# A change to a kernel

A Trainium2 kernel in raw Bass. Each change is traced through the code before it is run; then its result is given, and at the end why.

## The inputs

The reference program's inputs, by name, type and shape:

~~~text
x: float32 [6250, 128]
src: int32 [200000]
dst: int32 [200000]
edge_attr_128: float32 [200000, 128]
L0_gnn_W: float32 [128, 128]
L0_gnn_att_src: float32 [4, 32]
L0_gnn_att_dst: float32 [4, 32]
L0_gnn_bias: float32 [128]
L1_gnn_We: float32 [128, 128]
L1_gnn_be: float32 [128]
L1_gnn_W1: float32 [256, 128]
L1_gnn_b1: float32 [128]
L1_gnn_W2: float32 [128, 128]
L1_gnn_b2: float32 [128]
~~~

## The kernel

This version passes the check below. Parts that the changes do not touch are left out, as marked.

~~~python
import concourse.bass as bass
from concourse import mybir
from contextlib import ExitStack
FP32 = mybir.dt.float32
INT32 = mybir.dt.int32
BF16 = mybir.dt.bfloat16
ALU = mybir.AluOpType
ACT = mybir.ActivationFunctionType
AX = mybir.AxisListType
N = 6250
E = 200000
C = 128
H = 4
F = C // H
SLOPE = 0.2
EPS = 1e-5
NP = 125
NT = N // NP
SPLIT = 112
J = 18
GE = 128 * J
NG = -(-E // GE)
LAST = E - GE
DUP = NG * GE - E
DUP_P, DUP_J = DUP // J, DUP % J
FULL = (NG - 3) // 2
assert 0 < DUP < GE and NG % 2 == 1 and NG % 3 == 0 and NP * NT == N
NQ = NT // 2
assert NT % 2 == 0 and NQ % 2 == 1
X_CHUNKS = ((0, 10), (10, 30), (30, NT))
TAB_CHUNKS = 5
assert NQ % TAB_CHUNKS == 0
WIN = 128
TOP = N - WIN
NPAD = N + 150
BIG = 1e30
FAR = 1e6
NX = 48
assert NX >= N // WIN and NX % 2 == 0
DUMMY = N
TAB = C + H + 1
TW = TAB + H
ROW = 144
NK = 3
DL = H + NK * H // 2
QN = 3
QUART = J // QN
FIN = 18
MAGIC = 0x5f3759df
ST = TAB + C
NB = -(-N // 128)
WN = 7
WD = 96
KW = NB * WN
HP = 7
NPARTS = 7
PLACE = (WD - WN) * HP
OFF = KW // 2
KE = KW + KW % 2
CW = 50
LASTW = N - (NB - 1) * 128
NCH = -(-E // 128)
NEND = NCH - (NG - 1) * J
OW = J + 2
RT = -(-NCH // 128)
CPAD = RT * 128
assert (RT - 1) * 128 < NG * J <= CPAD <= GE and RT <= 16
FARHI = 1 << 20
PROW = 4480
assert NB < CW and OFF <= 256 and NB % 3 == 1 and NB * 128 <= NPAD and GE == J * 128
assert NPARTS * HP == NB
Y_LOAD = (32, 35, 41, 53)
EARLY = len(Y_LOAD)
JOB0 = 39
JOBS = 45
assert JOBS % 3 == 0
SPANS = ((0, 2, False), (2, 32, True), (32, 46, False), (46, 52, True), (52, 58, False), (58, 82, True),
         (82, NG, False))
FILL = (10, 14)
def parts_of(g):
    return sum(1 for at in Y_LOAD if g >= at + 3) if JOB0 <= g < JOB0 + JOBS else 0
assert all(lo % 2 == 0 and (not loop or hi % 2 == 0) for lo, hi, loop in SPANS)
for _lo, _hi, _loop in SPANS:
    assert not _loop or len({(parts_of(g - 1), parts_of(g), parts_of(g + 1)) for g in range(_lo, _hi)}) == 1
def gnn_kernel(nc, x, src, dst, attr, W, att_src, att_dst, bias0, We, be, W1, b1, W2, b2, out):
    ctx = ExitStack()
    with ctx:
        def sb(name, shape, dt=FP32):
            return ctx.enter_context(nc.sbuf_tensor(name, shape, dt))
        def sem(name):
            return ctx.enter_context(nc.semaphore(name))
        def dram(name, shape, dt=FP32):
            return nc.dram_tensor(name, shape, dt, kind="Internal").ap()
        table0 = dram("table0", [N, ROW])
        table1 = dram("table1", [N, C])
        dlogit = dram("dlogit", [NPAD, DL])
        peak = dram("peak", [NPAD, H])
        sums0 = dram("sums0", [NPAD, ST])
        sums1 = dram("sums1", [NPAD, C])
        resid = dram("resid", [N, C])
        adj = dram("adj", [NPARTS, 128, NPAD, HP], BF16)
        zpart = dram("zpart", [JOBS * 128, C])
        rel = dram("rel", [NG * J, 128], BF16)
        pro = sb("pro", [128, PROW])
        taken = [0]
        def shared(shape, dt=FP32):
            width = 1
            for n_ in shape[1:]:
                width *= n_
            words = width // 2 if dt == BF16 else width
            flat_ = pro[0:shape[0], taken[0]:taken[0] + words]
            taken[0] += words
            assert taken[0] <= PROW
            if dt == BF16:
                flat_ = flat_.bitcast(BF16)
            if len(shape) == 3:
                flat_ = flat_.rearrange("p (a c) -> p a c", c=shape[2])
            return flat_
        xsb = sb("xsb", [128, NT * C])
        xs = xsb[:, :].rearrange("p (t c) -> p t c", c=C)
        unit = shared([128, TW])
        tabb = sb("tabb", [128, NT * ROW])
        tab = tabb[:, :].rearrange("p (t c) -> p t c", c=ROW)
        SELW = J * WIN
        BIGW = 2 * J * ROW + 2 * J * C + 2 * SELW
        assert BIGW >= NT * ST
        big = sb("big", [128, BIGW])
        V = [big[:, b * J * ROW:(b + 1) * J * ROW].rearrange("p (j c) -> p j c", c=ROW) for b in range(2)]
        o = 2 * J * ROW
        AT = [big[:, o + b * J * C:o + (b + 1) * J * C].rearrange("p (j c) -> p j c", c=C) for b in range(2)]
        o += 2 * J * C
        SEL = [big[:, o + b * SELW:o + (b + 1) * SELW].rearrange("p (j w) -> p j w", w=WIN)
# ... lines 133 to 138 left out
        times = [big[:, o + 576 + i * 128:o + 704 + i * 128] for i in range(3)]
        assert 2 * CPAD + 960 <= 2 * SELW and 3 * CPAD <= 2 * J * ROW
        rowi = [big[:, i * CPAD:(i + 1) * CPAD].bitcast(INT32).rearrange("p (t e) -> p t e", e=128) for i in range(3)]
        srow, drow, hirow = rowi
        ADW = NB * 128 // 2
        AEW = NB * WD // 2
        assert 2 * ADW <= NT * C
        adjE = [xsb[:, b * AEW:(b + 1) * AEW].bitcast(BF16).rearrange("p (q x) -> p q x", q=NPARTS) for b in range(2)]
        BLK = HP * C
        PARTW = BLK // 2
        YPW = HP * NK * C // 2
# ... lines 150 to 154 left out
        Y1 = CA0 + J * CW // 2
        assert Y1 >= ADW and Y1 + BLK + YPW + C <= NT * ROW and 2 * AEW + YPW <= NT * C
        assert EARLY * PARTW + 2 * YPW <= PROW
        def split_rows(tile, at):
            return tile[:, at:at + YPW].bitcast(BF16).rearrange("p (h c) -> p h c", c=NK * C)
        def block_rows(tile, at, parts_):
            return tile[:, at:at + parts_ * PARTW].bitcast(BF16).rearrange("p (q x) -> p q x", q=parts_)
        stage_y = tabb[:, Y1:Y1 + BLK].rearrange("p (h c) -> p h c", c=C)
        zp = tabb[:, Y1 + BLK + YPW:Y1 + BLK + YPW + C]
# ... lines 164 to 170 left out
        T2 = late * (YPW + BLK)
        assert T2 + ADW <= BIGW and ADW <= NT * C - YPW
        tailA = [block_rows(xsb, 0, NPARTS), block_rows(tabb, 0, NPARTS), block_rows(big, T2, NPARTS)]
        winT = [a.rearrange("p q (d h) -> p q d h", h=HP) for a in tailA]
# ... lines 175 to 179 left out
        dsti = selb[:, 0:NG * J].bitcast(INT32).rearrange("p (g j) -> p g j", j=J)
        assert NG * J <= J * WIN
        relT = selT[:, 0:RT * 128].rearrange("p (t e) -> p t e", e=128)
        ranko = sb("ranko", [128, 1])
# ... lines 184 to 212 left out
        before = sb("before", [128, NG])
# ... lines 214 to 272 left out
        SH = DL + NK * H // 2
# ... lines 274 to 296 left out
        def bank(name):
            return ctx.enter_context(nc.psum_tensor(name, [128, 512], FP32))
# ... lines 299 to 317 left out
        def chunk_bank(c):
            return pab[0 if c == J - 1 else c % 3]
        pay = [pv[0], pv[1], pt[1]]
        relP = [pt[1][:, :].bitcast(BF16), pv[1][:, :].bitcast(BF16)]
        wps = pm[:, 400:400 + H * J].rearrange("p (j c) -> p j c", c=H)
        S = {}
        def s(name):
            if name not in S:
                S[name] = sem(name)
            return S[name]
        names = """x_in0 x_in1 x_in2 idx_dst consts_in prep pool_c unit_z iota_p pad_z pad_out rank_b w_t w_tc
            beb_done stats chain ln_a ln_sq ln_b h_ready h_tr h_trc h_mm h_ev split_dd d_f pmasks shifted
# ... lines 330 to 332 left out
            thru_c cont_b log_b pre1_b tailT_b tails_b cback_b carry_b pre2_b pkl_b pk_b mg_b mgs_b mnew_b nu_b
            sh_b fd_b fold_b sttr stcp look lks_b w_b wp_b vw_b am_b vm_b ms_b merged rel_tr rel_c rel_out rel_in selt_b oh_b ab_mm ab_ev adj_out
            fin x1_f nmr_f h_f ftr_f ht_f ym_f y_f xb_f xb_out y_out sum_in y_ready tab1_done tab1_out
            yl3 ys0 ysr ys1 ys2 adj0 adj1 adj2 mo_f ay_f l_f z_load z_add z_store xr_load zt_f
# ... lines 337 to 340 left out
        def nodes(ap, width_from, width_to):
            return ap[0:N, width_from:width_to].rearrange("(p t) c -> p t c", t=NT)
        def after(eng, sm, n, lag=0):
            if isinstance(n, int) and n - lag < 0:
                return
            eng.wait_ge(sm, n + (1 - lag))
        def after_dma(eng, sm, count):
            if isinstance(count, int) and count <= 0:
                return
            eng.wait_ge(sm, count * 16)
        def pairs(eng, body, count):
            for b in range(2):
                body(b, b, 0)
            with eng.Fori(1, count) as it:
                for b in range(2):
                    body(it * 2 + b, b, it)
        def groups(eng, body):
            pairs(eng, body, NG // 2)
            body(NG - 1, 0, NG // 2)
        def triples(eng, body, count):
            for k in range(3):
                body(k, k, 0)
            with eng.Fori(1, count) as it:
                for k in range(3):
                    body(it * 3 + k, k, it)
        def stage(eng, body):
            for lo, hi, loop in SPANS:
                if loop:
                    with eng.Fori(lo // 2, hi // 2) as it:
                        for b in range(2):
                            body(it * 2 + b, b, it, lo + b)
                else:
                    for n in range(lo, hi):
                        body(n, n % 2, n // 2, n)
        PAST = (NG // 2 + NX // 2 + 1, NG // 2 + NX // 2)
        def uncovered(eng):
            eng.wait_ge(s("ext_done"), 6)
            return eng.value_load(extn[0:1, 0:1], min_val=0, max_val=N)
        def extra_pairs(eng, body):
            with eng.Fori(NG // 2, NG // 2 + NX // 2) as it:
                for b in (1, 0):
                    body(it * 2 + (2 - b), b, it + (1 - b))
        def extra(eng, what, n, most):
            return eng.value_load(extrow[what][0:1, bass.DynSlice(n - NG, 1)], min_val=0, max_val=most)
        @block.sync
        def _(sp):
# ... lines 387 to 450 left out
            def load_places_of(n, b, it, start):
                after_dma(sp, s(f"gat{b}"), it * J)
                sp.sem_inc(s("turn"), 1)
                sp.dma_start(idx[b][:, :], src[bass.DynSlice(start, GE)].rearrange("(p j) -> p j", j=J))\
                    .then_inc(s(f"idx{b}"), 16)
            def load_attributes(n, b, start):
                after(sp, s("am_b"), n, 2)
                sp.dma_start(AT[b], attr[bass.DynSlice(start, GE), :].rearrange("(p j) c -> p j c", j=J))\
                    .then_inc(s(f"attr{b}"), 16)
            def load_edges(n, b, it, start):
                load_places_of(n, b, it, start)
                load_attributes(n, b, start)
# ... lines 463 to 482 left out
            def load_peak(n, b, base):
                after_dma(sp, s("m_store"), n)
                sp.dma_start(newold[b][:, 1, :], peak[bass.DynSlice(base, WIN), :]).then_inc(s("st_load"), 16)
                sp.dma_start(node[b][:, 0:DL], dlogit[bass.DynSlice(base, WIN), :]).then_inc(s("st_load"), 16)
            def load_rows(n):
                after(sp, s("look"), n, 1)
                sp.dma_start(selT, rel[bass.DynSlice(n * J, J), :].rearrange("(a j) e -> a (j e)", a=1)
                             .to_broadcast([128, GE])).then_inc(s("rel_in"), 16)
            def store_peak(n, b, base):
                after(sp, s("mnew_b"), n)
                sp.dma_start(peak[bass.DynSlice(base, WIN), :], newold[b][:, 0, :]).then_inc(s("m_store"), 16)
            def load_sums(n, base, is_extra=False):
                after_dma(sp, s("s_store"), n)
                if not is_extra:
                    after(sp, s("ftr_f"), n, 1)
                sp.dma_start(state[:, :], sums0[bass.DynSlice(base, WIN), :]).then_inc(s("s_load"), 16)
                if not is_extra:
                    after(sp, s("x1_f"), n, 1)
                    sp.dma_start(fxw[:, :], x[bass.DynSlice(base, WIN), :]).then_inc(s("xw_load"), 16)
            def store_sums(n, base):
                after(sp, s("merged"), n)
                sp.dma_start(sums0[bass.DynSlice(base, WIN), :], state[:, :]).then_inc(s("s_store"), 16)
            def store_residual(n, base):
                after_dma(sp, s("xb_out"), n)
                after(sp, s("xb_f"), n)
                sp.dma_start(resid[bass.DynSlice(base, WIN), :], fxb[:, :]).then_inc(s("xb_out"), 16)
            def store_projected(n, base):
                sp.wait_ge(s("y_out"), n * 16 + 16)
                after(sp, s("y_f"), n)
                sp.dma_start(sums1[bass.DynSlice(base, WIN), :], fy[:, :]).then_inc(s("y_out"), 16)
            def store_adjacency(n, b, like=0):
                head = sp.value_load(heads[0:1, bass.DynSlice(n, 1)], min_val=0, max_val=N - 1)
                sp.wait_ge(s("ab_ev"), n * J + (NEND if isinstance(n, int) and n == NG - 1 else J))
                after_dma(sp, s("adj_out"), n)
                if parts_of(like + 1):
                    sp.sem_inc(s("turn"), 1)
                    sp.wait_ge(s("aw_in"), n * 16 + (48 - JOB0 * 16))
                sp.dma_start(adj[:, :, bass.DynSlice(head, WD), :].rearrange("q l d h -> l q (d h)"), adjE[b])\
                    .then_inc(s("adj_out"), 16)
            def load_y(c):
                sp.dma_start(yf[c], sums1[c * HP * 128:(c + 1) * HP * 128, :].rearrange("(h l) c -> l h c", l=128))\
                    .then_inc(s(f"yl{max(c, EARLY - 1)}"), 16)
            def load_early_y(like):
                if like in Y_LOAD:
                    c = Y_LOAD.index(like)
                    after(sp, s("ys2"), c, 1)
                    sp.wait_ge(s("y_out"), like * 16)
                    load_y(c)
                    sp.wait_ge(s(f"yl{EARLY - 1}"), c * 16 + 16)
            def load_job(n, like):
                parts_ = parts_of(like + 1)
                if parts_:
                    sp.wait_ge(s("adj_out"), n * 16 - 16)
                    sp.sem_inc(s("turn"), 1)
                    after(sp, s("jb_mm"), n + 1 - JOB0, 1)
                    sp.sem_inc(s("turn"), 1)
                    at = n * 128 + (128 - JOB0 * 128)
                    sp.dma_start(jobA[:, 0:parts_, :], adj[0:parts_, :, bass.DynSlice(at, 128), :]
                                 .rearrange("q l d h -> l q (d h)")).then_inc(s("aw_in"), 16)
            def store_job(n, like):
                if parts_of(like):
                    after(sp, s("jb_ev"), n - JOB0)
                    sp.sem_inc(s("turn"), 1)
                    at = n * 128 - JOB0 * 128
                    sp.dma_start(zpart[bass.DynSlice(at, 128), :], zp).then_inc(s("zp_out"), 16)
            sp.wait_ge(s("rel_c"), 3)
            sp.dma_start(rel[0:full, :].rearrange("(t r) e -> r t e", r=128), relT[:, 0:RT - 1, :])\
# ... lines 550 to 556 left out
            def base_of(g):
                return sp.value_load(basei[0:1, bass.DynSlice(g, 1)], min_val=0, max_val=TOP)
            def item(n, b, it, like):
                base = base_of(n)
# ... lines 561 to 571 left out
                ahead = None
                if not isinstance(n, int) or n + 2 < NG - 1:
                    ahead = (n + 2) * GE
                elif n + 2 == NG - 1:
# ... lines 576 to 601 left out
            def load_adjacency(w):
                p0 = parts_of(w + JOB0)
                sp.dma_start(tailA[w % 3][:, p0:, :], adj[p0:, :, w * 128:w * 128 + 128, :]
                             .rearrange("q l d h -> l q (d h)")).then_inc(s(f"adj{w % 3}"), 16)
            def load_z(w):
                sp.dma_start(state[:, 0:C], sums1[w * 128:w * 128 + 128, :]).then_inc(s("z_load"), 16)
                if w < JOBS:
                    sp.dma_start(state[:, C:2 * C], zpart[w * 128:w * 128 + 128, :]).then_inc(s("zp_load"), 16)
            def load_residual(w):
                rows = LASTW if w == NB - 1 else 128
                sp.dma_start(fxw[0:rows, :], resid[w * 128:w * 128 + rows, :]).then_inc(s("xr_load"), 16)
# ... lines 613 to 636 left out
            def load_idx(n, b, it, start):
                sp.wait_ge(s(f"gat{b}"), (it + PAST[b]) * (16 * J))
                sp.sem_inc(s("turn"), 1)
                sp.dma_start(idx2[b][:, :], src[bass.DynSlice(start, GE)].rearrange("(p j) -> p j", j=J))\
                    .then_inc(s(f"idx{b}"), 16)
            def extra_item(n, b, it):
                load_edges(n, b, it, extra(sp, 2, n, LAST))
                base = extra(sp, 1, n, N)
                load_peak(n, b, base)
                store_peak(n, b, base)
                load_sums(n, base, True)
                store_sums(n, base)
                sp.wait_ge(s("s_store"), n * 16 + 16)
                sp.sem_inc(s("turn"), 1)
            def sum_again(n, base):
                sp.wait_ge(s("z_store"), n * 16 + 16)
                sp.dma_start(state[:, 0:C], sums1[bass.DynSlice(base, WIN), :]).then_inc(s("z_load"), 16)
                after(sp, s("z_add"), n + NB)
                sp.dma_start(sums1[bass.DynSlice(base, WIN), :], state[:, 0:C]).then_inc(s("z_store"), 16)
                sp.wait_ge(s("z_store"), n * 16 + 32)
                sp.sem_inc(s("turn"), 1)
            def again_item2(n, b, it):
                load_idx(n, b, it, n * GE if not isinstance(n, int) or n < NG - 1 else LAST)
                sum_again(n, base_of(n))
            def extra_item2(n, b, it):
                load_idx(n, b, it, extra(sp, 2, n, LAST))
                sum_again(n, extra(sp, 1, n, N))
# ... lines 664 to 769 left out
            def gather(b, it, rows, table, index, gat, ix, n=None):
                pool.wait_ge(s(f"{ix}{b}"), it * 16 + 16)
                pool.sem_inc(s("turn"), 1)
                for j in range(J):
                    if n is not None and j % QUART == 0 and not (isinstance(n, int) and n < 2):
                        pool.wait_ge(s("vm_b"), n * QN + (j // QUART + 1 - 2 * QN))
                        pool.sem_inc(s("turn"), 1)
                    pool.indirect_dma_start(
                        out=V[b][:, j, 0:rows], out_offset=None, in_=table,
                        in_offset=bass.IndirectOffsetOnAxis(ap=index[b][:, j:j + 1], axis=0))\
                        .then_inc(s(f"{gat}{b}"), 16)
            pool.wait_ge(s("tab0_out"), 32 * TAB_CHUNKS)
            def item(n, b, it):
                gather(b, it, ROW, table0, idx, "gat", "idx", n)
            def extra_item(n, b, it):
                gather(b, it, ROW, table0, idx, "gat", "idx", n)
            pool.wait_ge(s("row_tr"), RT)
            groups(pool, item)
            def first_item2(n, b, it):
                pool.wait_ge(s("ay_f"), n + (NB - 1))
                gather(b, it + PAST[b], C, table1, idx2, "gat", "idx")
# ... lines 791 to 803 left out
        def _(act):
            def a(out_, in_, func, name, **kw):
                return nc.scalar.activation(out_, in_, func, **kw).then_inc(s(name), 1)
            act.wait_ge(s("pad_z"), 1)
            a(iotap, iotaf[:, :], ACT.Copy, "iota_p")
# ... lines 809 to 821 left out
            def standard_deviation(k):
                act.wait_ge(s("ln_a"), k)
                a(lnw[0:NP, 1, :], lnw[0:NP, 0, :], ACT.Sqrt, "ln_sq", bias=epsc[0:NP, 0:1])
            def normalise(t, b, i):
                return nc.scalar.activation(
                    hb[b][0:NP, i, :], xs[0:NP, bass.DynSlice(t, 1), :].rearrange("p a c -> p (a c)"),
                    ACT.Relu, scale=rstd[0:NP, bass.DynSlice(t, 1)], bias=nmr[0:NP, bass.DynSlice(t, 1)])
            standard_deviation(1)
            act.wait_ge(s("ln_b"), 1)
            def node0(q, b, it):
                after(act, s("h_tr"), q, 2)
                for i in range(2):
                    ins = normalise(q * 2 + i, b, i)
                ins.then_inc(s("h_ready"), 1)
            pairs(act, node0, NQ // 2)
            node0(NQ - 1, 0, NQ // 2)
            def pair_row(t):
                half = (pm, pt[0])[t % 2]
                act.wait_ge(s("row_tr"), t + 1)
                for i, to in enumerate((keyp, lop, keycp)):
                    a(to[:, t * 256:(t + 1) * 256].rearrange("p (c e) -> p c e", e=2),
                      half[:, i * 128:(i + 1) * 128].rearrange("p (c e) -> p c e", e=1).to_broadcast([128, 128, 2]),
                      ACT.Copy, "row_key", bias=float(-OFF))
            act.wait_ge(s("offs_b"), 3)
            for t in range(RT):
                pair_row(t)
            for i, lo, hi, rows in ((0, 0, 8, 128), (1, 8, RT - 1, 128), (1, RT - 1, RT, NG * J - (RT - 1) * 128)):
                act.wait_ge(s("rel_tr"), i + 1)
                a(relT[0:rows, lo:hi, :], relP[i][0:rows, (lo - 8 * i) * 128:(hi - 8 * i) * 128]
                  .rearrange("p (t e) -> p t e", e=128), ACT.Copy, "rel_c")
            def normalise_window(m):
                after(act, s("nmr_f"), m)
                a(fh[:, :], fx[:, :], ACT.Relu, "h_f", scale=fy0[:, 0:1], bias=fnm[:, 0:1])
            def evacuate_window(m):
                after(act, s("ftr_f"), m)
                a(fhT[:, :], finT, ACT.Copy, "ht_f")
            def load_places(n, lo, hi):
                _, at = nc.values_load_multi_w_load_instructions(
                    offs[0:1, bass.DynSlice(n * OW + lo, hi - lo)], engines=[mybir.EngineType.Activation], min_val=0,
                    max_val=PLACE, skip_runtime_bounds_check_because="each is clipped to these bounds where it is made")
                return at
            def keep_adjacency(n, b, lo, hi):
                if isinstance(n, int) and n == NG - 1:
                    hi = min(hi, NEND)
                at = load_places(n, lo, hi) if lo < hi else []
                for c in range(lo, hi):
                    act.wait_ge(s("ab_mm"), n * J + (c + 1))
                    if not (isinstance(n, int) and n == 0 and c == 0):
                        act.wait_ge(s("ab_ev"), n * J + c)
                    a(adjE[b][:, :, bass.DynSlice(at[c - lo], WN * HP)],
                      chunk_bank(c).rearrange("p (q x) -> p q x", q=NPARTS), ACT.Copy, "ab_ev")
            def y_part(c, k):
                if k == 0:
                    act.wait_ge(s(f"yl{max(c, EARLY - 1)}"), 16 * (c + 1) if c < EARLY else 16)
                    a(yt[c][:, :, 0:C], yf[c], ACT.Copy, "ys0")
                else:
                    after(act, s("ysr"), c)
                    a(yt[c][:, :, C:2 * C], yf[c], ACT.Copy, "ys1")
            def item(n, b, it, like=0, is_extra=False):
                finish_before = not is_extra and not (isinstance(n, int) and n == 0)
                after(act, s("thruT_b"), n)
                if not (isinstance(n, int) and n == 0):
                    act.wait_ge(s("tails_b"), n)
                a(thruT[:, :], thruP, ACT.Copy, "thru_c")
                if finish_before:
                    keep_adjacency(n - 1, 1 - b, 15, 18)
                after(act, s("sel_b"), n)
                if not (isinstance(n, int) and n < 2):
                    act.wait_ge(s("vm_b"), n * QN - QN)
                after(act, s("am_b"), n, 2)
                a(SEL[b], selH, ACT.Copy, "selc_b")
                if not is_extra:
                    after_dma(act, s("adj_out"), n - 1)
                    keep_adjacency(n, b, 0, 3)
                else:
                    after(act, s("look"), n, 1)
                    for r in range(3):
                        act.wait_ge(s("sttr"), n * 3 + (r + 1 - 3 * NG))
                        a(selT[:, r * 768:(r + 1) * 768], ptH[:, 0:768], ACT.Copy, "stcp")
                after(act, s("fd_b"), n)
                a(fold[b][:, :], fd[:, :], ACT.Exp, "fold_b")
                if finish_before:
                    normalise_window(n - 1)
                if not is_extra:
                    keep_adjacency(n, b, 3, 6)
                if like - 2 in Y_LOAD:
                    y_part(Y_LOAD.index(like - 2), 1)
                act.wait_ge(s("lks_b"), n * 5 + 5)
                a(wps, lre[:, :, :], ACT.Exp, "wp_b")
                a(V[b][:, :, C:C + H], lre[:, :, :], ACT.Exp, "w_b")
                if finish_before:
                    evacuate_window(n - 1)
# ... lines 914 to 928 left out
            def item2(w, k, it):
                rows = LASTW if isinstance(w, int) and w == NB - 1 else 128
                after(act, s("zt_f"), w)
                a(fhT[:, 0:rows], pt[0][:, 0:rows], ACT.Relu, "zu_f", bias=b1s[:, 0:1])
            triples(act, item2, NB // 3)
            item2(NB - 1, 0, NB // 3)
            def node1(t, b, it):
                n = t + NQ
                act.wait_ge(s("h_tr"), n - 1)
                normalise(t, b, 0).then_inc(s("h_ready"), 1)
                a(hb[b][0:NP, 1, :], allsum[0:NP, bass.DynSlice(t, 1), TAB:ST].rearrange("p a c -> p (a c)"),
                  ACT.Copy, "y_ready")
            def node2(t, b, it):
                after(act, s("zc_t"), t, 2)
                a(hb[b][0:NP, 0, :], zin[0:NP, bass.DynSlice(t, 1), :].rearrange("p a c -> p (a c)"),
                  ACT.Copy, "zc_r")
                after(act, s("zc_t"), t)
                a(hT[b][:, 0, 0:NP], pt[b][:, 0:NP], ACT.Relu, "zc_u", bias=b1s[:, 0:1])
# ... lines 947 to 955 left out
        def _(pe):
# ... lines 957 to 969 left out
            def project0(q, b):
                after(pe, s("h_trc"), q)
                for i in range(2):
                    ins = nc.tensor.matmul(pv[b][0:NP, i * TW:(i + 1) * TW], hT[b][:, i, 0:NP], wcat[:, :],
                                           start=True, stop=True)
                ins.then_inc(s("h_mm"), 1)
            def node0(q, b, it):
                after(pe, s("h_ready"), q)
                after(pe, s("h_trc"), q, 2)
                for i in range(2):
                    ins = nc.tensor.transpose(pt[b][:, i * 128:i * 128 + NP], hb[b][0:NP, i, :],
                                              ident[0:NP, 0:NP])
                ins.then_inc(s("h_tr"), 1)
                if not (isinstance(q, int) and q == 0):
                    project0(q - 1, 1 - b)
# ... lines 985 to 1029 left out
            for i, (lo, hi) in enumerate(((0, 8), (8, RT))):
                for t in range(lo, hi):
                    cut = min(128, NG * J - t * 128)
                    ins = nc.tensor.transpose(relP[i][0:cut, (t - lo) * 128:(t - lo + 1) * 128],
                                              relv[:, t * 128:t * 128 + cut, 0], identH[:, :])
                ins.then_inc(s("rel_tr"), 1)
            pe.wait_ge(s("ext_cols"), 2)
            nc.tensor.matmul(pv[0][0:1, 256:257], wide[:, :], ones[:, 0:1], start=True, stop=True)\
                .then_inc(s("col_mm"), 1)
            pe.wait_ge(s("colr_b"), 1)
            pe.wait_ge(s("row_key"), 3 * RT)
            pe.wait_ge(s("iota_p"), 6)
            pe.wait_ge(s("ext_done"), 6)
            pe.wait_ge(s("rel_c"), 3)
            def dve_read_lookups(n):
                pe.wait_ge(s("lks_b"), n * 5 + 1)
            def transpose_window(m):
                if not (isinstance(m, int) and m == NG - 1):
                    dve_read_lookups(m + 1)
                after(pe, s("h_f"), m)
                after(pe, s("y_f"), m, 1)
                after(pe, s("merged"), m)
                nc.tensor.transpose(finT[:, 0:C], fh[:, :], ident[:, :])
                nc.tensor.transpose(finT[:, C:2 * C], state[:, TAB:ST], ident[:, :]).then_inc(s("ftr_f"), 1)
            def project_window(m):
                after(pe, s("ht_f"), m)
                nc.tensor.matmul(finY, fhT[:, 0:C], w1a[:, :], start=True, stop=False)
                nc.tensor.matmul(finY, fhT[:, C:2 * C], wew[:, :], start=False, stop=True).then_inc(s("ym_f"), 1)
            def adjacency(m, lo, hi, like=0):
                for c in range(lo, min(hi, NEND) if isinstance(m, int) and m == NG - 1 else hi):
                    if c % 3 == 0:
                        pe.wait_ge(s("oh_b"), m * 9 + 3 * (c // 6 + 1))
                    if not (isinstance(m, int) and m == 0 and c < 3):
                        behind = {0: 0, J - 1: 1}.get(c, 2)
                        pe.wait_ge(s("ab_ev"), m * J + (c - behind))
                    if c == 2 and parts_of(like):
                        after(pe, s("jb_ev"), m - JOB0)
                    alone = isinstance(m, int) and m == 0 and c == 0
                    to = chunk_bank(c)
                    ins = nc.tensor.matmul(to, ohl[:, c, :], ohk[:, c, 0:KW], start=True, stop=alone)
                    if not alone:
                        ins = nc.tensor.matmul(to.rearrange("p (q x) -> p q x", q=NPARTS)[:, :, 0:HP],
                                               ohl[:, (c - 1) % J, :],
                                               ohc[:, (c - 1) % J, 0:NB].rearrange("p (q x) -> p q x", q=NPARTS),
                                               start=False, stop=True)
                    ins.then_inc(s("ab_mm"), 1)
            def job(n, like, lo, hi):
                total = HP * parts_of(like)
                hi = min(hi, total)
                if lo >= hi:
                    return
                if lo == 0:
                    if isinstance(n, int):
                        pe.wait_ge(s("ys2"), parts_of(like))
                    pe.wait_ge(s("aw_in"), n * 16 + (16 - JOB0 * 16))
                    pe.wait_ge(s("ab_ev"), n * J - (J - 15))
                for i in range(lo, hi):
                    q, h = divmod(i, HP)
                    ins = nc.tensor.matmul(jobP, jobT[:, q, :, h], yt[q][:, h, :], start=(i == 0),
                                           stop=(i == total - 1))
                if hi == total:
                    ins.then_inc(s("jb_mm"), 1)
            def item(n, b, it, like=0, is_extra=False):
                finish_before = not is_extra and not (isinstance(n, int) and n == 0)
                def attribute_sums(lo, hi):
                    for j in range(lo, hi):
                        ins = nc.tensor.matmul(sumA[b], SEL[b][:, j, :], AT[b][:, j, :],
                                               start=(j == 0), stop=(j == J - 1))
                    return ins
                after(pe, s("thru4_b"), n)
                nc.tensor.transpose(thruP, thru4[b][:, :], ident[:, :]).then_inc(s("thruT_b"), 1)
                job(n, like, 0, FILL[0])
                after(pe, s("pre1_b"), n)
                after(pe, s("thru_c"), n)
                nc.tensor.transpose(tailT, pre1[:, :, J - 1], ident[:, :]).then_inc(s("tailT_b"), 1)
                job(n, like, FILL[0], FILL[1])
                after(pe, s("tails_b"), n)
                nc.tensor.matmul(cback, tails[:, 0:128], ident[0:H, 0:H], start=True, stop=True)\
                    .then_inc(s("cback_b"), 1)
                if finish_before:
                    adjacency(n - 1, 15, 18)
                after(pe, s("sel_b"), n)
                if is_extra:
                    for r in range(3):
                        pe.wait_ge(s("stcp"), n * 3 + (r + 1 - 3 * NG))
                        for q in range(6):
                            ins = nc.tensor.transpose(ptH[:, q * 128:(q + 1) * 128], selH[:, 6 * r + q, :],
                                                      identH[:, :])
                        ins.then_inc(s("sttr"), 1)
                job(n, like, FILL[1], NB)
                after(pe, s("pkl_b"), n)
# ... lines 1121 to 1161 left out
            def project1(t, b):
                pe.wait_ge(s("h_trc"), t + (NQ + 1))
                nc.tensor.matmul(pv[b][0:NP, 0:C], hT[b][:, 0, 0:NP], w1a[:, :], start=True, stop=False)
                nc.tensor.matmul(pv[b][0:NP, 0:C], hT[b][:, 1, 0:NP], wew[:, :], start=False, stop=True)\
                    .then_inc(s("h_mm"), 1)
            def node1(t, b, it):
                after(pe, s("y_ready"), t)
                n = t + NQ
                pe.wait_ge(s("h_ready"), n + 1)
                pe.wait_ge(s("h_trc"), n - 1)
                nc.tensor.transpose(pt[b][:, 0:NP], hb[b][0:NP, 0, :], ident[0:NP, 0:NP])
                nc.tensor.transpose(pt[b][:, 128:128 + NP], hb[b][0:NP, 1, :], ident[0:NP, 0:NP])\
                    .then_inc(s("h_tr"), 1)
                if not (isinstance(t, int) and t == 0):
                    project1(t - 1, 1 - b)
            def transpose_z(w, k):
                rows = LASTW if isinstance(w, int) and w == NB - 1 else 128
                after(pe, s("z_add"), w)
                after(pe, s("zu_f"), w, 1)
                nc.tensor.transpose(pt[0][:, 0:rows], cols[k][0:rows, :], ident[0:rows, 0:rows]).then_inc(s("zt_f"), 1)
            def project_z(w):
                rows = LASTW if isinstance(w, int) and w == NB - 1 else 128
                after(pe, s("zu_f"), w)
                after(pe, s("zo_f"), w, 1)
                nc.tensor.matmul(pa[0][0:rows, 0:C], fhT[:, 0:rows], w2s[:, :], start=True, stop=True)\
                    .then_inc(s("zy_f"), 1)
# ... lines 1188 to 1210 left out
            def again_item2(n, b, it):
                after(pe, s("mo_f"), n)
                pe.wait_ge(s(f"gat{b}"), (it + PAST[b]) * (16 * J) + 16 * J)
                if not (isinstance(n, int) and n < 2):
                    pe.wait_ge(s("z_add"), n + (NB - 1))
                for j in range(J):
                    ins = nc.tensor.matmul(pv[b][:, 0:C], SEL[b][:, j, :], V[b][:, j, 0:C],
                                           start=(j == 0), stop=(j == J - 1))
                ins.then_inc(s("ay_f"), 1)
            def node2(t, b, it):
                after(pe, s("zc_r"), t)
                after(pe, s("zc_u"), t, 2)
                nc.tensor.transpose(pt[b][:, 0:NP], hb[b][0:NP, 0, :], ident[0:NP, 0:NP]).then_inc(s("zc_t"), 1)
                after(pe, s("zc_u"), t)
                after(pe, s("zc_o"), t, 2)
                nc.tensor.matmul(pv[b][0:NP, 0:C], hT[b][:, 0, 0:NP], w2s[:, :], start=True, stop=True)\
                    .then_inc(s("zc_m"), 1)
# ... lines 1228 to 1235 left out
        def _(dve):
            v = nc.vector
            count = [0]
            def link(ins):
                count[0] += 1
                ins.then_inc(s("chain"), 1)
                dve.wait_ge(s("chain"), count[0])
            def row(t3, t, lo, hi):
                return t3[0:NP, bass.DynSlice(t, 1), lo:hi].rearrange("p a c -> p (a c)")
            def layernorm(k):
                for i, (first, end) in enumerate(X_CHUNKS):
# ... lines 1247 to 1272 left out
            def result0(q, b):
                after(dve, s("h_mm"), q)
                v.tensor_tensor(tab[0:NP, bass.DynSlice(q * 2, 2), 0:TW],
                                pv[b][0:NP, 0:2 * TW].rearrange("p (a c) -> p a c", a=2),
                                unit[0:NP, :].rearrange("p (a c) -> p a c", a=1).to_broadcast([NP, 2, TW]),
                                ALU.add).then_inc(s("h_ev"), 1)
            def transposed(b):
                return pt[b][:, 0:256].rearrange("p (a c) -> p a c", a=2)[:, :, 0:NP]
            def node0(q, b, it):
                after(dve, s("h_tr"), q)
                v.tensor_copy(hT[b][:, :, 0:NP], transposed(b)).then_inc(s("h_trc"), 1)
                if not (isinstance(q, int) and q == 0):
                    result0(q - 1, 1 - b)
# ... lines 1286 to 1337 left out
            def estep(ins):
                ins.then_inc(s("ext"), 1)
                ext_count[0] += 1
                dve.wait_ge(s("ext"), ext_count[0])
# ... lines 1342 to 1344 left out
            shift_by = WIN.bit_length() - 1
            assert 1 << shift_by == WIN
            estep(v.tensor_tensor(spani[:, :], lasts[:, :], firsts[:, :], ALU.subtract))
            estep(v.tensor_scalar(spani[:, :], spani[:, :], shift_by, None, ALU.arith_shift_right))
# ... lines 1349 to 1381 left out
            dve.wait_ge(s("col_mm"), 1)
            v.tensor_copy(flag[0:1, 5:6], pv[0][0:1, 256:257]).then_inc(s("colr_b"), 1)
            dve.wait_ge(s("colr_b"), 1)
            estep(v.tensor_tensor(extw[0:1, 0:NG - 1], firsts[0:1, 1:NG], firsts[0:1, 0:NG - 1], ALU.subtract))
            estep(v.tensor_reduce(flag[0:1, 0:1], extw[0:1, 0:NG - 1], AX.X, ALU.max))
            estep(v.tensor_scalar(flag[0:1, 0:1], flag[0:1, 0:1], float(-WIN), None, ALU.add))
            estep(v.tensor_copy(flag[0:1, 1:2], firsts[0:1, 0:1]))
            estep(v.tensor_scalar(flag[0:1, 2:3], firsts[0:1, NG - 1:NG], -1.0, float(TOP), ALU.mult, ALU.add))
            estep(v.tensor_copy(flag[0:1, 3:4], upto[0:1, NG - 1:NG]))
            estep(v.tensor_reduce(flag[0:1, 4:5], flag[0:1, 0:4], AX.X, ALU.max))
            late_by = extw[0:1, 0:JOBS + EARLY]
            estep(v.scalar_tensor_tensor(out=extw[0:1, 0:JOBS], in0=iotaf[0:1, 0:JOBS], scalar=128.0,
                                         in1=firsts[0:1, JOB0 - 2:JOB0 - 2 + JOBS], op0=ALU.mult, op1=ALU.subtract))
            for c, at in enumerate(Y_LOAD):
                estep(v.tensor_scalar(extw[0:1, JOBS + c:JOBS + c + 1], firsts[0:1, at - 2:at - 1], -1.0,
                                      float(HP * 128 * (c + 1) - 128), ALU.mult, ALU.add))
            estep(v.tensor_reduce(flag[0:1, 8:9], late_by, AX.X, ALU.max))
            estep(v.tensor_scalar(flag[0:1, 8:9], flag[0:1, 8:9], 128.0, None, ALU.add))
            for f_ in range(5, 9):
                estep(v.tensor_tensor(flag[0:1, 4:5], flag[0:1, 4:5], flag[0:1, f_:f_ + 1], ALU.max))
            v.tensor_scalar(extn[0:1, 0:1], flag[0:1, 4:5], 0.0, None, ALU.max).then_inc(s("ext_done"), 1)
            dve.wait_ge(s("iota_p"), 7)
            dve.wait_ge(s("tab0_out"), 32 * TAB_CHUNKS)
            dve.wait_ge(s("tab_out"), 32 * (TAB_CHUNKS + 1))
            dve.wait_ge(s("peak_out"), 16 * 4)
            def equal(to, count, width, pairs_):
                v_in = iotaK[:, 0:width].rearrange("p (a w e) -> p a w e", a=1, e=2)\
                    .to_broadcast([128, count, width // 2, 2])
                at = pairs_.rearrange("p (j a e) -> p j a e", a=1, e=2).to_broadcast([128, count, width // 2, 2])
                return v.tensor_tensor(to.rearrange("p j (w e) -> p j w e", e=2), v_in, at, ALU.is_equal)
            def select(n, b, extra_group=None):
                after(dve, s("mg_b"), n, 1)
                after(dve, s("selc_b"), n, 1)
                if extra_group is None:
                    at = drp[:, bass.DynSlice(n, 1), :].rearrange("p a j -> p (a j)")
                else:
                    v.tensor_scalar(drxp[b][:, :].rearrange("p (j e) -> p j e", e=2),
                                    dd[:, bass.DynSlice(extra_group, 1), :].rearrange("p a (j e) -> p (a j) e", e=1)
                                    .to_broadcast([128, J, 2]), exto[:, bass.DynSlice(n - NG, 1)], None,
                                    ALU.subtract).then_inc(s("drx_b"), 1)
                    dve.wait_ge(s("drx_b"), n - (NG - 1))
                    at = drxp[b][:, :]
                equal(selH, J, WIN, at).then_inc(s("sel_b"), 1)
            def edge_marks(n, t):
                if not (isinstance(n, int) and n == 0):
                    dve.wait_ge(s("ab_mm"), n * J + (6 * t + 7 - J))
                js = slice(6 * t, 6 * t + 6)
                at = bass.DynSlice(n * (2 * J) + 12 * t, 12)
                equal(ohl[:, js, :], 6, 128, lop[:, at]).then_inc(s("oh_b"), 1)
                equal(ohk[:, js, :], 6, KE, keyp[:, at]).then_inc(s("oh_b"), 1)
                equal(ohc[:, js, :], 6, CW, keycp[:, at]).then_inc(s("oh_b"), 1)
            def split(n, k, full, rest, part, name):
                dve.wait_ge(s(name), n * 5 + (k + 1))
                if k == 0:
                    ins = v.tensor_copy(part[0], full)
                elif k == 1:
                    ins = v.tensor_tensor(rest, full, part[0], ALU.subtract)
                elif k == 2:
                    ins = v.tensor_copy(part[1], rest)
                else:
                    ins = v.tensor_tensor(part[2], rest, part[1], ALU.subtract)
                ins.then_inc(s(name), 1)
            def split_peaks(n, k):
                split(n, k, pkf[:, :, :], pkr[:, :, :], [peaks[:, :, i * H:(i + 1) * H] for i in range(NK)], "pk_b")
            def split_shift(n, b, k):
                split(n, k, node[b][:, SH:SH + H], shr[:, :],
                      [parts[b][:, (NK + i) * H:(NK + i + 1) * H] for i in range(NK)], "sh_b")
            def rescale_state(n, b):
                dve.wait_ge(s("s_load"), n * 16 + 16)
                after(dve, s("fold_b"), n)
                st4 = state[:, 0:C].rearrange("p (h f) -> p h f", f=F)
                v.tensor_tensor(st4, st4, fold[b][:, :].rearrange("p (h a) -> p h a", a=1)
                                .to_broadcast([128, H, F]), ALU.mult).then_inc(s("ms_b"), 1)
                v.tensor_tensor(state[:, C:C + H], state[:, C:C + H], fold[b][:, :], ALU.mult)\
                    .then_inc(s("ms_b"), 1)
            def add_sums(n, b):
                dve.wait_ge(s("vm_b"), n * QN + QN)
                dve.wait_ge(s("ms_b"), n * 2 + 2)
                v.tensor_tensor(state[:, :], state[:, :], pv[b][:, 0:ST], ALU.add).then_inc(s("merged"), 1)
            def done(m, k):
                dve.wait_ge(s("fin"), m * FIN + k)
            def finish_weights(m):
                after(dve, s("merged"), m)
                v.reciprocal(frd[:, :], state[:, C:C + H]).then_inc(s("fin"), 1)
                after(dve, s("y_f"), m, 1)
                v.tensor_copy(fdeg[:, :], state[:, TAB - 1:TAB]).then_inc(s("fin"), 1)
            def finish_mean(m):
                done(m, 2)
                v.tensor_tensor(fo[:, :].rearrange("p (h f) -> p h f", f=F),
                                state[:, 0:C].rearrange("p (h f) -> p h f", f=F),
                                frd[:, :].rearrange("p (h a) -> p h a", a=1).to_broadcast([128, H, F]), ALU.mult)\
                    .then_inc(s("fin"), 1)
            def finish_bias(m):
                done(m, 3)
                v.tensor_tensor(fo[:, :], fo[:, :], b0s[:, :], ALU.add).then_inc(s("fin"), 1)
            def finish_residual(m):
                done(m, 4)
                dve.wait_ge(s("xw_load"), m * 16 + 16)
                v.scalar_tensor_tensor(out=fx[:, :], in0=fo[:, :], scalar=0.0, in1=fxw[:, :],
                                       op0=ALU.max, op1=ALU.add).then_inc(s("x1_f"), 1)
            def finish_stats(m):
                after(dve, s("x1_f"), m)
                v.bn_stats(fst[:, :], fx[:, :]).then_inc(s("fin"), 1)
            def finish_b2(m):
                after_dma(dve, s("xb_out"), m)
                v.tensor_tensor(fxb[:, :], fx[:, :], b2s[:, :], ALU.add).then_inc(s("xb_f"), 1)
            def finish_variance(m):
                done(m, 5)
                dve.sem_inc(s("turn"), 1)
                v.bn_aggr(fmv[:, :], fst[:, :]).then_inc(s("fin"), 1)
            def finish_eps(m):
                done(m, 6)
                v.tensor_scalar(fve[:, :], fmv[:, 1:2], EPS, None, ALU.add).then_inc(s("fin"), 1)
            def finish_halve(m):
                done(m, 7)
                v.tensor_scalar(fy1[:, :].bitcast(INT32), fve[:, :].bitcast(INT32), 1, None,
                                ALU.arith_shift_right).then_inc(s("fin"), 1)
            def finish_guess(m):
                done(m, 8)
                v.tensor_scalar(fy0[:, :].bitcast(INT32), fy1[:, :].bitcast(INT32), -1.0, float(MAGIC),
                                ALU.mult, ALU.add).then_inc(s("fin"), 1)
            def newton_square(m, r):
                done(m, 9 + 3 * r)
                v.scalar_tensor_tensor(out=fy1[:, :], in0=fy0[:, :], scalar=fve[:, 0:1], in1=fy0[:, :],
                                       op0=ALU.mult, op1=ALU.mult).then_inc(s("fin"), 1)
            def newton_factor(m, r):
                done(m, 10 + 3 * r)
                v.tensor_scalar(fy1[:, :], fy1[:, :], -0.5, 1.5, ALU.mult, ALU.add).then_inc(s("fin"), 1)
            def newton_step(m, r):
                done(m, 11 + 3 * r)
                v.tensor_tensor(fy0[:, :], fy0[:, :], fy1[:, :], ALU.mult).then_inc(s("fin"), 1)
            def finish_shift(m):
                done(m, 18)
                v.scalar_tensor_tensor(out=fnm[:, :], in0=fmv[:, 0:1], scalar=-1.0, in1=fy0[:, :],
                                       op0=ALU.mult, op1=ALU.mult).then_inc(s("nmr_f"), 1)
            def finish_projection(m):
                after(dve, s("ym_f"), m)
                dve.wait_ge(s("y_out"), m * 16 + 16)
                v.scalar_tensor_tensor(out=fy[:, :], in0=bew[:, :], scalar=fdeg[:, 0:1], in1=finY,
                                       op0=ALU.mult, op1=ALU.add).then_inc(s("y_f"), 1)
            def y_part(c, k):
                if k == 0:
                    after(dve, s("ys0"), c)
                    v.tensor_tensor(yf[c], yf[c], yt[c][:, :, 0:C], ALU.subtract).then_inc(s("ysr"), 1)
                else:
                    after(dve, s("ys1"), c)
                    v.tensor_tensor(yt[c][:, :, 2 * C:3 * C], yf[c], yt[c][:, :, C:2 * C], ALU.subtract)\
                        .then_inc(s("ys2"), 1)
            def keep_job(n, like):
                if parts_of(like):
                    after(dve, s("jb_mm"), n - JOB0)
                    after_dma(dve, s("zp_out"), n - JOB0)
                    v.tensor_reduce(zp, jobP.rearrange("p (k c) -> p c k", k=NK), AX.X, ALU.add)\
                        .then_inc(s("jb_ev"), 1)
            def item(n, b, it, like=0, g=None):
                is_extra = g is not None
                first = is_extra or (isinstance(n, int) and n == 0)
                m = None if first else n - 1
                def between(step, *more):
                    if m is not None:
                        step(m, *more)
# ... lines 1543 to 1565 left out
                if m is not None:
                    add_sums(m, 1 - b)
                if not (is_extra or (isinstance(n, int) and n < 2)):
                    finish_projection(n - 2)
                between(finish_weights)
# ... lines 1571 to 1689 left out
            def add_residual(w):
                rows = LASTW if isinstance(w, int) and w == NB - 1 else 128
                dve.wait_ge(s("xr_load"), w * 16 + 16)
                after_dma(dve, s("z_out"), w)
                after(dve, s("zy_f"), w)
                v.tensor_tensor(fy[0:rows, :], pa[0][0:rows, 0:C], fxw[0:rows, :], ALU.add).then_inc(s("zo_f"), 1)
            def item2(w, k, it):
                rows = LASTW if isinstance(w, int) and w == NB - 1 else 128
                if not (isinstance(w, int) and w == 0):
                    add_residual(w - 1)
                has_job = not isinstance(w, int) or w < JOBS
                if has_job:
                    dve.wait_ge(s("z_load"), w * 16 + 16)
# ... lines 1703 to 1718 left out
            def again_item2(n, b, it, g=None):
# ... lines 1720 to 1724 left out
                after(dve, s("l_f"), n + NB)
                at = drx[b][:, :].rearrange("p (j c) -> p j c", c=1)
                v.tensor_tensor(SEL[b], iotaf[:, :].rearrange("p (a w) -> p a w", a=1).to_broadcast([128, J, WIN]),
                                at.to_broadcast([128, J, WIN]), ALU.is_equal).then_inc(s("mo_f"), 1)
                dve.wait_ge(s("z_load"), (n + NB) * 16 + 16)
                after(dve, s("ay_f"), n + NB)
                v.tensor_tensor(state[:, 0:C], state[:, 0:C], pv[b][:, 0:C], ALU.add).then_inc(s("z_add"), 1)
            def node2(t, b, it):
                after(dve, s("zc_m"), t)
                v.tensor_tensor(row(tab, t, 0, C), pv[b][0:NP, 0:C], row(xs, t, 0, C), ALU.add)\
                    .then_inc(s("zc_o"), 1)
# ... lines 1736 to 1749 left out
                def result1(t, b):
                    dve.wait_ge(s("h_mm"), t + (NQ + 1))
                    v.scalar_tensor_tensor(out=row(tab, t, 0, C), in0=bew[0:NP, :],
                                           scalar=row(allsum, t, TAB - 1, TAB), in1=pv[b][0:NP, 0:C],
                                           op0=ALU.mult, op1=ALU.add).then_inc(s("h_ev"), 1)
                def node1(t, b, it):
                    dve.wait_ge(s("h_tr"), t + (NQ + 1))
                    v.tensor_copy(hT[b][:, :, 0:NP], transposed(b)).then_inc(s("h_trc"), 1)
                    if not (isinstance(t, int) and t == 0):
                        result1(t - 1, 1 - b)
# ... lines 1760 to 1769 left out
CONSTS = 1 + 2 * H + 4 + 2 + 2
PADS = 0
for _wd in (DL, H, ST, C):
    PADS += -(-((NPAD - N) // 75 * _wd) // (ST - C - H))
_INS = ['x', 'src', 'dst', 'edge_attr_128', 'L0_gnn_W', 'L0_gnn_att_src', 'L0_gnn_att_dst', 'L0_gnn_bias',
        'L1_gnn_We', 'L1_gnn_be', 'L1_gnn_W1', 'L1_gnn_b1', 'L1_gnn_W2', 'L1_gnn_b2']
def kernel(**inputs):
# ... lines 1777 to 1782 left out
    for name in _INS:
        a = _np.ascontiguousarray(inputs[name])
        arrays[f"in_{name}_dram"] = a
        args.append(nc.dram_tensor(f"in_{name}_dram", a.shape, _mybir.dt.from_np(a.dtype), kind="ExternalInput").ap())
    args.append(nc.dram_tensor("out_0_dram", (N, C), _mybir.dt.float32, kind="ExternalOutput").ap())
    gnn_kernel(nc, *args)
    r = _run(nc, [arrays], core_ids=[0])
    return r.results[0]["out_0_dram"]
~~~

## The check

Each version is built for the chip and then run in the instruction-level simulator with its race detector on. The run must end, and the outputs must be finite and agree with the reference within bounds. A version can fail by a data race, a semaphore race, a deadlock, NaN or inf, wrong values, a read of memory that it has not written, or a refusal by the build. The simulator fills memory that was never written with NaN and refuses most reads of bytes that still belong to an earlier tile.

## Change 1, to the kernel above

~~~diff
--- before.py
+++ after.py
@@ -62,6 +62,7 @@
 NCH = -(-E // 128)
 NEND = NCH - (NG - 1) * J
 OW = J + 2
+assert J % 3 == 0 and NEND % 3 == 0
 RT = -(-NCH // 128)
 CPAD = RT * 128
 assert (RT - 1) * 128 < NG * J <= CPAD <= GE and RT <= 16
@@ -77,6 +78,7 @@
 SPANS = ((0, 2, False), (2, 32, True), (32, 46, False), (46, 52, True), (52, 58, False), (58, 82, True),
          (82, NG, False))
 FILL = (10, 14)
+TRI = J // 3
 def parts_of(g):
     return sum(1 for at in Y_LOAD if g >= at + 3) if JOB0 <= g < JOB0 + JOBS else 0
 assert all(lo % 2 == 0 and (not loop or hi % 2 == 0) for lo, hi, loop in SPANS)
@@ -865,7 +867,8 @@
                     hi = min(hi, NEND)
                 at = load_places(n, lo, hi) if lo < hi else []
                 for c in range(lo, hi):
-                    act.wait_ge(s("ab_mm"), n * J + (c + 1))
+                    if c % 3 == 0:
+                        act.wait_ge(s("ab_mm"), n * TRI + (c // 3 + 1))
                     if not (isinstance(n, int) and n == 0 and c == 0):
                         act.wait_ge(s("ab_ev"), n * J + c)
                     a(adjE[b][:, :, bass.DynSlice(at[c - lo], WN * HP)],
@@ -1072,7 +1075,8 @@
                                                ohl[:, (c - 1) % J, :],
                                                ohc[:, (c - 1) % J, 0:NB].rearrange("p (q x) -> p q x", q=NPARTS),
                                                start=False, stop=True)
-                    ins.then_inc(s("ab_mm"), 1)
+                    if c % 3 == 2:
+                        ins.then_inc(s("ab_mm"), 1)
             def job(n, like, lo, hi):
                 total = HP * parts_of(like)
                 hi = min(hi, total)
@@ -1424,7 +1428,7 @@
                 equal(selH, J, WIN, at).then_inc(s("sel_b"), 1)
             def edge_marks(n, t):
                 if not (isinstance(n, int) and n == 0):
-                    dve.wait_ge(s("ab_mm"), n * J + (6 * t + 7 - J))
+                    dve.wait_ge(s("ab_mm"), n * TRI + (2 * t + 3 - TRI))
                 js = slice(6 * t, 6 * t + 6)
                 at = bass.DynSlice(n * (2 * J) + 12 * t, 12)
                 equal(ohl[:, js, :], 6, 128, lop[:, at]).then_inc(s("oh_b"), 1)
~~~

### Trace

1. Hunks in diff order.
 - Constants: `assert J % 3 == 0 and NEND % 3 == 0` and `TRI = J // 3` are added.
 - ScalarE, `keep_adjacency`: the wait on `ab_mm` now stands only at c % 3 == 0, with target n*TRI + c//3 + 1. It guards reads of the `pab` PSUM banks and writes of `adjE`.
 - TensorE, `adjacency`: `ab_mm` is raised only where c % 3 == 2.
 - VectorE, `edge_marks`: the wait before rewriting `ohl`, `ohk`, `ohc` becomes n*TRI + 2t + 3 - TRI.

2. Constants. GE = 128*18 = 2304, and NG = ceil(200000/2304) = 87. NCH = ceil(200000/128) = 1563, so NEND = 1563 - 86*18 = 15. Both remainders by 3 are 0 and TRI = 6. J and NEND are defined before their use, so the new assertion holds.

3. Counting. A full group raises `ab_mm` at c = 2, 5, 8, 11, 14, 17, which is six times. The last group stops at 15 chunks and raises it five times, its last at c = 14. ScalarE in group n waits at c = 0, 3, 6, 9, 12, 15 for 6n+1 to 6n+6. Totals agree between producer and consumer, so no target lies beyond the possible count.

4. Do the evacuations without a wait of their own read finished matmuls? For c = 1 and 2 the wait at c = 0 covers the matmul of c = 2. TensorE matmuls complete in program order according to the Trainium skill's TensorE page, so chunks 0 and 1 are done as well. Data order for a triple holds.

5. Can TensorE reach the third chunk before any of the triple is evacuated? The wait is `pe.wait_ge(s("ab_ev"), m * J + (c - behind))`, with behind = 2 for most chunks.
 - Group 0, c = 0, 1, 2: skipped by the m == 0 and c < 3 test. Banks 0, 1, 2 fill, and `ab_mm` becomes 1.
 - c = 3: needs `ab_ev` 1, which is chunk 0 evacuated. ScalarE needs `ab_mm` 1 for it, so this moves on.
 - c = 4 needs 2, c = 5 needs 3. Chunks 0 to 2 all stand behind `ab_mm` 1. `ab_mm` becomes 2.
 - Middle triple, c = 9, 10, 11: needs 7, 8, 9, all evacuations of earlier triples. It moves on.
 - Next group, m = 1: c = 0 needs 18, c = 1 needs 17, c = 2 needs 18. None needs an evacuation inside its own triple.

6. The last triple of a full group, c = 15, 16, 17, has the exception: `return pab[0 if c == J - 1 else c % 3]`. Chunk 15 takes bank 0, chunk 16 bank 1, and chunk 17 bank 0 again. The wait follows it: `behind = {0: 0, J - 1: 1}.get(c, 2)` gives behind = 1 at c = 17.
 - TensorE, m = 0: c = 15 needs `ab_ev` 13, c = 16 needs 14, c = 17 needs 16.
 - `ab_ev` 16 means chunks 0 to 15 have been evacuated.
 - ScalarE at c = 15 waits for `ab_mm` >= 0*6 + 15//3 + 1 = 6.
 - The increments before that are at c = 2, 5, 8, 11, 14, which leave 5. The sixth is attached to the matmul of c = 17.
 TensorE therefore needs the evacuation of chunk 15 to issue chunk 17, and ScalarE needs chunk 17 to evacuate chunk 15.

7. Can something outside the pair break the cycle? Both calls are printed, in item 1: `adjacency(n - 1, 15, 18)` on TensorE and `keep_adjacency(n - 1, 1 - b, 15, 18)` on ScalarE. Parts of `item` are left out, but chunk 15 is evacuated in this printed call and c = 17 is matmulled in the other. In the passing code, the wait at c = 15 was for 16, raised by the matmul of c = 15 itself, so there was no cycle. Now `ab_mm` stays at 5 and `ab_ev` at 15.

8. `edge_marks`, briefly. For t = 0 the target is 6(n-1)+3, chunk 8 of the former group. For t = 1 it is chunk 14. For t = 2 it is 6n+1, chunk 2 of group n. Slots 6t to 6t+5 are last read by chunk 6t+6 (`ohl[:, (c - 1) % J, :]`), so each target is late enough. The t = 2 target needs only marks of t = 0, since c = 0 waits for `oh_b` 9n+3. Where the calls stand on VectorE is left out; this cannot free the cycle of step 6.

9. Weighing. Triple counting keeps data order, but the shared bank 0 makes chunk 17 depend on chunk 15 within one triple. The circular wait is met on every schedule at group 0's last triple, during item 1, before any adjacency is complete. No race or wrong value is found ahead of it. The forecast is a deadlock between TensorE and ScalarE.

Verdict before the run: it deadlocks (chance of passing: 2 in 100).

### Result

The version deadlocked.

~~~text
DeadlockException: Deadlock detected!
simulate(): machine quiescent with 12 timeline(s) still parked — deadlock:
  Core 0: PE waits for ACT, ACT waits for PE.
  The program has branches, so an instruction said to be still to come may never run.
  Core 0: PE is stuck at I-13733 (Matmult, kernel.py:1072): ab_ev (Sem204) is 15 and must be >= 16. ACT I-6516 (Activation, kernel.py:808) would add 1, but comes 2 instructions after I-6511, where ACT is stuck; 575 more instructions would add to it.
  Core 0: ACT is stuck at I-6511 (EventSemaphore, just before kernel.py:808): ab_mm (Sem203) is 5 and must be >= 6. PE I-13734 (Matmult, kernel.py:1074) would add 1, but comes 1 instruction after I-13733, where PE is stuck; 191 more instructions would add to it.
  Core 0: DVE is stuck at I-22451 (TensorScalarPtr, kernel.py:1608): mg_b (Sem179) is 1 and must be >= 2. PE I-13755 (Matmult, kernel.py:1127) would add 1, but comes 20 instructions after I-13733, where PE is stuck; 33 more instructions would add to it.
  Core 0: PL is stuck at I-5439 (EventSe
~~~

## Trying a fix

Step 6 found this cycle: TensorE stands at chunk 17 with `ab_ev` 15 of 16, ScalarE at chunk 15 with `ab_mm` 5 of 6. A raise at chunk 16 cuts it. Step 8's chunk 2 target similarly crosses the `jb_ev` gate, so chunk 0 gets its own raise.

~~~diff
--- before.py
+++ after.py
@@ -79,5 +79,5 @@
          (82, NG, False))
 FILL = (10, 14)
-TRI = J // 3
+TRI = J // 3 + 2
 def parts_of(g):
     return sum(1 for at in Y_LOAD if g >= at + 3) if JOB0 <= g < JOB0 + JOBS else 0
@@ -868,6 +868,6 @@
                 at = load_places(n, lo, hi) if lo < hi else []
                 for c in range(lo, hi):
-                    if c % 3 == 0:
-                        act.wait_ge(s("ab_mm"), n * TRI + (c // 3 + 1))
+                    if c % 3 == 0 or c == J - 1:
+                        act.wait_ge(s("ab_mm"), n * TRI + (c // 3 + 2 + c // (J - 1)))
                     if not (isinstance(n, int) and n == 0 and c == 0):
                         act.wait_ge(s("ab_ev"), n * J + c)
@@ -1076,5 +1076,5 @@
                                                ohc[:, (c - 1) % J, 0:NB].rearrange("p (q x) -> p q x", q=NPARTS),
                                                start=False, stop=True)
-                    if c % 3 == 2:
+                    if c % 3 == 2 or c in (0, J - 2):
                         ins.then_inc(s("ab_mm"), 1)
             def job(n, like, lo, hi):
@@ -1429,5 +1429,5 @@
             def edge_marks(n, t):
                 if not (isinstance(n, int) and n == 0):
-                    dve.wait_ge(s("ab_mm"), n * TRI + (2 * t + 3 - TRI))
+                    dve.wait_ge(s("ab_mm"), n * TRI + (2 * t + 4 + t // 2 - TRI))
                 js = slice(6 * t, 6 * t + 6)
                 at = bass.DynSlice(n * (2 * J) + 12 * t, 12)
~~~

A full group raises `ab_mm` eight times, after chunks 0, 2, 5, 8, 11, 14, 16 and 17. Chunk 15 waits for the seventh, chunk 17 for the eighth, so chunk 15 leaves bank 0 before chunk 17 fills it. `edge_marks` targets become chunks 8 and 14 of the former group and chunk 0 of this one. The remaining risk is the unprinted call order, where chunks 8 and 14 stand later than the former 6 and 12. That is likely harmless. Chance of passing: 88 in 100.

The patched version passed the check.

The run confirms that the patched version ends and passes; it was not run on a chip. The raise at chunk 16 cures the cycle. Whether the raise at chunk 0 was needed rests on where `keep_job` and `edge_marks` are called, in left-out lines, so it is a precaution. Eight raises a group give up part of the change, which had six.

## Why change 1 failed

The deciding rule comes from the code and the message: two in-order engine streams may not each wait for an increment that stands behind the other's wait. Before the change every chunk raised `ab_mm` itself, so an evacuation waited for no chunk after its own. The same waits would hang a chip (not run), since the Trainium skill's debugging page lists unsatisfiable semaphore waits as a cause of hangs.

The trace in hindsight. Step 6 decided it, and the first result settled step 7's question of whether anything outside the pair breaks the cycle. Recounted and holding: NG 87, NEND 15, TRI 6 in the failing version, and the waits for 13, 14 and 16. Step 8 speaks of marks alone: it leaves out that chunk 2 also waits for `jb_ev` in the groups with a job. The failing run stopped before chunk 15 of group 0 was evacuated, so it did not test the order of steps 4 and 8 beyond that. The patched version keeps chunks 8 and 14 as targets of `edge_marks` and passes, but takes chunk 0 in place of chunk 2, so no run printed here tests the chunk 2 target.

To carry over. When per-item semaphore increments are thinned to one per batch, check for each batch whether any producer at or before the raise waits, directly or through another engine, for a consumer that itself waits for that raise, above all where an irregular buffer choice shortens the reuse distance.
